# A change to a kernel

A Trainium2 kernel in raw Bass. Each change is traced through the code before it is run; then its result is given, and at the end why.

## The inputs

The reference program's inputs, by name, type and shape:

~~~text
L0_attn_a_x: float32 [16, 256, 256]
L0_attn_a_w_qkv: float32 [3072, 256]
L0_attn_a_w_o: float32 [256, 2048]
L0_attn_a_qn_g: float32 [128]
L0_attn_a_qn_b: float32 [128]
L0_attn_a_kn_g: float32 [128]
L0_attn_a_kn_b: float32 [128]
L0_attn_b_ln1_g: float32 [256]
L0_attn_b_ln1_b: float32 [256]
L0_attn_b_ln2_g: float32 [256]
L0_attn_b_ln2_b: float32 [256]
L0_attn_b_tm_decay: float32 [256]
L0_attn_b_tm_first: float32 [256]
L0_attn_b_tm_mk: float32 [1, 1, 256]
L0_attn_b_tm_mv: float32 [1, 1, 256]
L0_attn_b_tm_mr: float32 [1, 1, 256]
L0_attn_b_Wk: float32 [256, 256]
L0_attn_b_Wv: float32 [256, 256]
L0_attn_b_Wr: float32 [256, 256]
L0_attn_b_Wo: float32 [256, 256]
L0_attn_b_cm_mk: float32 [1, 1, 256]
L0_attn_b_cm_mr: float32 [1, 1, 256]
L0_attn_b_Wkey: float32 [1024, 256]
L0_attn_b_Wval: float32 [256, 1024]
L0_attn_b_Wcr: float32 [256, 256]
L0_ffn_w_gate: float32 [1024, 256]
L0_ffn_w_up: float32 [1024, 256]
L0_ffn_w_down: float32 [256, 1024]
~~~

## The kernel

This version passes the check below. Parts that the changes do not touch are left out, as marked.

~~~python
from contextlib import ExitStack
import concourse.bass as bass
from concourse import mybir
F32 = mybir.dt.float32
F32R = mybir.dt.float32r
BF16 = mybir.dt.bfloat16
ALU = mybir.AluOpType
ACT = mybir.ActivationFunctionType
AX = mybir.AxisListType
P = 128
NSEQ, SEQ, HID = 16, 256, 256
NB = SEQ // P
NK = HID // P
HEADS, KV, D = 16, 4, 128
REP = HEADS // KV
NG = KV
GW = (REP + 2) * D
QC = REP * D
FF = 1024
NF = FF // P
EPS = 1e-5
MASKED = -1e30
BANK = 512
def nth(per, i, k):
    value = i * per + k + 1
    return max(value, 1) if isinstance(value, int) else value
def products(pe, out, lhs, rhs, first, last):
    passes = ((0, 0), (0, 1), (1, 0))
    for n, (a, b) in enumerate(passes):
        mm = pe.matmul(out, lhs[a], rhs[b], start=first and n == 0, stop=last and n == 2, skip_group_check=True)
    return mm
def kernel_program(nc, x_in, w_group, w_out, qg, qb, kg, kb, cos_t, sin_t, ident_in, identb_in, mask_in,
                   w_tail, cols_in, out):
    ctx = ExitStack()
    with ctx:
        def sb(name, shape, dt=F32, c=ctx):
            return c.enter_context(nc.sbuf_tensor(name, shape, dt))
        def sem(name):
            return ctx.enter_context(nc.semaphore(name))
        x = sb("x", [P, NSEQ * NB, HID])
        ident = sb("ident", [P, P])
        banks = [ctx.enter_context(nc.psum_tensor(f"bank{n}", [P, BANK], F32)) for n in range(8)]
        x_loaded = [sem("x_first_loaded"), sem("x_rest_loaded")]
        const_loaded = sem("const_loaded")
        with ExitStack() as mem:
            attention(nc, lambda n, s, d=F32: sb(n, s, d, mem), sem, banks, x, ident, x_loaded, const_loaded,
                      x_in, w_group, w_out, qg, qb, kg, kb, cos_t, sin_t, ident_in, identb_in, mask_in)
        with ExitStack() as mem:
            tail(nc, lambda n, s, d=F32: sb(n, s, d, mem), sem, banks, x, ident, w_tail, cols_in)
        store(nc, sem, x, out)
def store(nc, sem, x, out):
    stored = sem("stored")
    with nc.Block() as block:
        @block.sync
        def _(sp):
            sp.dma_start(out.rearrange("s (b p) c -> p (s b) c", p=P), x[:, :, :]).then_inc(stored, 16)
            sp.wait_ge(stored, 16)
def attention(nc, sb, sem, banks, x, ident, x_loaded, const_loaded,
              x_in, w_group, w_out, qg, qb, kg, kb, cos_t, sin_t, ident_in, identb_in, mask_in):
# ... lines 60 to 67 stand in the diff
    bias = sb("bias", [P, 2, D])
    tabA = sb("tabA", [P, 2, NB, D])
    tabB = sb("tabB", [P, 2, NB, D])
    tabC = sb("tabC", [P, 2, NB, D])
    xhat = sb("xhat", [P, NB, HID])
    ln_stats = sb("ln_stats", [P, NB, 6])
    ln_mv = sb("ln_mv", [P, NB, 2])
# ... lines 75 to 80 stand in the diff
    ssum = sb("ssum", [P, 3, REP])
    ve = sb("ve", [P, 3, REP])
    rstd = sb("rstd", [P, 3, REP])
    qn = sb("qn", [P, 3, QC])
    m1 = sb("m1", [P, 3, QC])
    m2 = sb("m2", [P, 3, QC])
    v = [sb(f"v_{p}", [P, NG, NB, D], F32R) for p in ("hi", "lo")]
    qT = [sb(f"qT_{p}", [P, 3, QC], F32R) for p in ("hi", "lo")]
    probs = sb("probs", [P, 3, BANK])
    negmax = sb("negmax", [P, 8])
    psum_ = sb("rowsum", [P, 8])
# ... lines 92 to 94 left out
    A = banks[0:2]
    T = banks[2:5]
    S = banks[5:7]
    W = banks[7]
    UA, US = 3, 3
    UT = 8 * NG + 1
    w_loaded = [sem(f"w_loaded{n}") for n in range(6)]
    w_hi, w_free = sem("w_hi"), sem("w_free")
    tab = sem("tab")
# ... lines 104 to 121 stand in the diff
        return (t is None or 0 <= t < NG * NSEQ), (g - lag) % NG
    def step(i, g, lag):
        return (i, g - lag)
    def more(i):
        return not isinstance(i, int) or i < NSEQ - 1
    def use_qk(g): return 8 * g
    def use_p(g): return 8 * g + 3
    def use_x(): return 8 * (NG - 1) + 6
# ... lines 130 to 152 left out
    cent = sem("centred")
    with nc.Block() as block:
        @block.sync
        def _(sp):
            xv = x_in.rearrange("s (b p) c -> p (s b) c", p=P)
            sp.dma_start(x[:, 0:NB, :], xv[:, 0:NB, :]).then_inc(x_loaded[0], 16)
            for n in range(len(pieces)):
# ... lines 160 to 167 stand in the diff
                                     (bias[:, 0, :], qb.partition_broadcast(P)), (bias[:, 1, :], kb.partition_broadcast(P))):
                        sp.dma_start(dst, src).then_inc(const_loaded, 16)
                if n >= STG:
                    sp.wait_ge(w_free, n - STG + 1)
                src = w_group[a, b] if kind == "g" else w_out[:, a:a + b, :].rearrange("p h n -> p (h n)")
                sp.dma_start(piece_stage(n), src).then_inc(w_loaded[n % STG], 16)
            sp.dma_start(x[:, NB:, :], xv[:, NB:, :]).then_inc(x_loaded[1], 16)
        @block.tensor
        def _(pe):
# ... lines 177 to 183 stand in the diff
                for k in range(NK):
                    for b in range(NB):
                        mm = pe.transpose(T[xbank][:, (k * NB + b) * P:(k * NB + b + 1) * P],
                                          xhat[:, b, k * P:(k + 1) * P], ident[:, :])
                mm.then_inc(t_ready, 1)
            xbank = use_x() % 3
            def body(i, g):
                def project(u):
                    bank = A[(UA * g + u) % 2]
                    pe.wait_ge(qn_ready, nth(UA * NG, i, UA * g + u - 1))
                    if g == 0 and u == 0:
                        pe.wait_ge(t_split, nth(UT, i, 1))
# ... lines 196 to 198 left out
                    for b in ((u,) if u < 2 else (0, 1)):
                        for k in range(NK):
                            cols = slice(0, QC) if u < 2 else slice(QC, GW)
                            o = bank[:, :] if u < 2 else bank[:, b * 2 * D:(b + 1) * 2 * D]
                            mm = products(pe, o, [w[:, k, b * P:(b + 1) * P] for w in xT],
                                          [w[:, k, g, cols] for w in wg], k == 0, k == NK - 1)
                    mm.then_inc(qkv_ready, 1)
                def turn_qk():
                    ok, _ = real(i, g, 1)
                    if not ok:
# ... lines 209 to 222 stand in the diff
                    ok, _ = real(i, g, 2)
                    if not ok:
                        return skip(pe, t_ready, i, g, use_p(g), 3)
                    pe.wait_ge(p_ready, nth(NG, i, g - 2 + 1))
                    for u in range(3):
                        use = use_p(g) + u
                        pe.wait_ge(t_split, nth(UT, i, 1 + use - 2))
                        for h in range(REP):
                            src = (probs[:, 0, h * P:(h + 1) * P] if u == 0 else
# ... lines 232 to 255 stand in the diff
                        return skip(pe, t_ready, i, g, use_o(g), 2)
                    pe.wait_ge(t_split, nth(UT, i, 1 + use_p(g) + 3))
                    pe.wait_ge(v_ready, nth(NG, i, g - 2 + 1))
                    for b in range(NB):
                        use = use_o(g) + b
                        pe.wait_ge(t_split, nth(UT, i, 1 + use - 2))
                        for kb_ in range(b + 1):
                            mm = products(pe, T[use % 3][:, :], [w[:, gv, kb_, :] for w in v],
                                          [w[:, b + kb_, :, :].rearrange("p h q -> p (h q)") for w in pT],
                                          kb_ == 0, kb_ == b)
                        mm.then_inc(t_ready, 1)
                def project_out():
                    ok, go = real(i, g, 3)
                    if not ok:
                        return
                    pe.wait_ge(t_split, nth(UT, i, 1 + (use_o(g - 1) + 2 if g else use_o(NG - 1) + 2 - UT)))
                    if go == 0:
                        if isinstance(i, int) and i == 0:
                            pe.wait_ge(w_free, len(pieces))
                        pe.wait_ge(wo_added, nth(1, i, 0 if g == 3 else -1))
                    for b in range(NB):
                        for h in range(REP):
                            mm = products(pe, W[:, b * HID:(b + 1) * HID], [w[:, b, h, :] for w in oT],
                                          [w[:, go * REP + h, :] for w in wo],
                                          go == 0 and b == 0 and h == 0, go == NG - 1 and h == REP - 1)
                    if go == NG - 1:
                        mm.then_inc(wo_ready, 1)
                new = not isinstance(i, int) or i < NSEQ
                if new:
                    project(0)
# ... lines 286 to 297 stand in the diff
                turn_x(i + 1 if more(i) else i)
            run(pe, body, begin)
        @block.scalar
        def _(act):
            def begin():
                for s in (sq_ready, qn_ready, v_hi, t_hi, s_exp):
                    act.sem_inc(s, 1)
                for n in range(len(pieces)):
# ... lines 306 to 309 left out
                    if n == 2 * NG - 1:
                        split_hi(0, 0, xT[0][:, :, :].rearrange("p k n -> p (k n)"), xb)
            xb = use_x() % 3
            def split_hi(i, count, dst, bank, width=BANK):
                act.wait_ge(t_ready, nth(UT, i, count + 1))
                act.copy(dst, T[bank][:, 0:width]).then_inc(t_hi, 1)
# ... lines 316 to 337 stand in the diff
                        a = act.activation(qn[:, u, h * D:(h + 1) * D], bank[:, at:at + D], ACT.Copy,
                                           scale=rstd[:, u, h:h + 1])
                    a.then_inc(qn_ready, 1)
                def hi_qk():
                    if not real(i, g, 1)[0]:
                        return skip(act, t_hi, i, g, use_qk(g), 3)
                    act.wait_ge(s_ready, nth(US * NG, i, US * (g - 1)))
                    for u in range(3):
                        w = QC if u < 2 else NB * P
                        split_hi(i, 1 + use_qk(g) + u, qT[0][:, u, 0:w], (use_qk(g) + u) % 3, w)
                def hi_probs():
                    if not real(i, g, 2)[0]:
# ... lines 350 to 368 stand in the diff
                    for b in range(NB):
                        split_hi(i, 1 + use_o(g) + b, oT[0][:, b, :, :].rearrange("p h q -> p (h q)"), (use_o(g) + b) % 3)
                new = not isinstance(i, int) or i < NSEQ
                if new:
                    square(0)
                    square(1)
                hi_qk()
# ... lines 376 to 397 stand in the diff
                pool.tensor_tensor(ln_rstd[:, :], ln_ve[:, :], half[:, 0:NB], ALU.pow).then_inc(ln_r, 1)
# ... lines 399 to 410 stand in the diff
                    if u < 2:
                        b = tabB[:, 0, u:u + 1, :].rearrange("p o (s d) -> p o s d", s=2).broadcast_to([P, n, 2, D // 2])
                    else:
                        b = tabB[:, 1, :, :].rearrange("p b (s d) -> p b s d", s=2)
                    pool.tensor_tensor(o[:, :, ::-1, :], q, b, ALU.mult).then_inc(m2_ready, 1)
                if new:
                    power(0)
                    power(1)
                    if g == 0 and isinstance(i, int):
                        pool.wait_ge(tab, 6)
# ... lines 421 to 424 left out
                    if g == 2:
                        if more(i):
                            ln_power(i + 1)
            run(pool, body, begin)
# ... lines 429 to 435 stand in the diff
                ln_apply(0)
                for n in range(len(pieces)):
                    dve.wait_ge(w_loaded[n % STG], 16 * (n // STG + 1))
                    st = piece_stage(n)
                    if pieces[n][0] == "g":
                        heads = st.rearrange("p (h d) -> p h d", d=D)[:, 0:REP + 1, :]
                        dve.tensor_reduce(csum[:, :], heads, AX.X, ALU.add).then_inc(cent, 1)
                        dve.wait_ge(cent, 2 * n + 1)
                        dve.scalar_tensor_tensor(heads, csum[:, :].unsqueeze(2).broadcast_to([P, REP + 1, D]), -1.0 / D,
                                                 heads, ALU.mult, ALU.add).then_inc(cent, 1)
                    dve.wait_ge(w_hi, n + 1)
                    dve.tensor_tensor(piece_ap(n, 1), st, piece_ap(n, 0).bitcast(F32), ALU.subtract).then_inc(w_free, 1)
                    if n == 2 * NG - 1:
                        split_lo(0, 0, xT[0][:, :, :].rearrange("p k n -> p (k n)"),
# ... lines 450 to 462 stand in the diff
                        dve.wait_ge(tab, 8)
                    dve.scalar_tensor_tensor(m1[:, 0, 0:NB * D].rearrange("p (b d) -> p b d", b=NB), sin[:, :, :], s, b,
                                             ALU.mult, ALU.mult).then_inc(tab, 1)
                    dve.wait_ge(tab, 7 + 2 * w)
                    for half_ in range(2):
                        lo, hi = half_ * D // 2, (1 - half_) * D // 2
# ... lines 469 to 471 left out
                    i_.then_inc(tab, 1)
                dve.wait_ge(tab, 10)
            def ln_stat(i):
                if isinstance(i, int) and i < 2:
                    dve.wait_ge(x_loaded[i], 16)
                for b in range(NB):
                    xb = x[:, bass.ds(i * NB + b, 1), :].rearrange("p o c -> p (o c)")
                    a = dve.bn_stats(ln_stats[:, b, :], xb)
                a.then_inc(ln_s, 1)
                dve.wait_ge(ln_s, nth(1, i, 1))
# ... lines 482 to 486 left out
                dve.tensor_scalar(ln_ve[:, :], ln_mv[:, :, 1], EPS, None, ALU.add).then_inc(ln_v, 1)
            def ln_apply(i):
                dve.wait_ge(ln_r, nth(1, i, 1))
                for b in range(NB):
                    xb = x[:, bass.ds(i * NB + b, 1), :].rearrange("p o c -> p (o c)")
                    a = dve.tensor_scalar(xhat[:, b, :], xb, ln_mv[:, b, 0:1], ln_rstd[:, b:b + 1], ALU.subtract, ALU.mult)
                a.then_inc(ln_x, 1)
            def split_lo(i, count, hi, lo, bank, width=BANK):
                dve.wait_ge(t_hi, nth(UT, i, count + 1))
# ... lines 496 to 509 stand in the diff
                    n = REP if u < 2 else NB
# ... lines 511 to 516 stand in the diff
                    dve.tensor_tensor(v[1][:, g, :, :], kv[:, :, 1, :], v[0][:, g, :, :].bitcast(F32),
                                      ALU.subtract).then_inc(v_ready, 1)
                def lo_qk():
                    if not real(i, g, 1)[0]:
                        return skip(dve, t_split, i, g, use_qk(g), 3)
# ... lines 522 to 524 left out
                def lo_probs():
                    if not real(i, g, 2)[0]:
                        return skip(dve, t_split, i, g, use_p(g), 3)
                    for u in range(3):
                        split_lo(i, 1 + use_p(g) + u, pT[0][:, u, :, :].rearrange("p h q -> p (h q)"),
                                 pT[1][:, u, :, :].rearrange("p h q -> p (h q)"), (use_p(g) + u) % 3)
                def lo_o():
                    if not real(i, g, 2)[0]:
                        return skip(dve, t_split, i, g, use_o(g), 2)
# ... lines 534 to 579 stand in the diff
                    if more(i):
                        ln_apply(i + 1)
                    if not isinstance(i, int) or i >= 1:
                        dve.wait_ge(wo_ready, nth(1, i, 0))
                        xb = x[:, bass.ds((i - 1) * NB, NB), :].rearrange("p b c -> p (b c)")
                        dve.tensor_tensor(xb, W[:, :], xb, ALU.add).then_inc(wo_added, 1)
            run(dve, body, begin)
PW = 2 * BANK
# ... lines 588 to 591 left out
def norm_state(sb, sem, name):
    return {
        "stats": sb(f"{name}_stats", [P, NB, 6]), "mv": sb(f"{name}_mv", [P, NB, 2]), "ve": sb(f"{name}_ve", [P, NB]),
        "rstd": sb(f"{name}_rstd", [P, NB]), "spare": sb(f"{name}_spare", [P, 1]),
        "stats_made": sem(f"{name}_stats_made"), "aggregated": sem(f"{name}_aggregated"),
        "var_ready": sem(f"{name}_var_ready"), "rstd_ready": sem(f"{name}_rstd_ready"), "normed": sem(f"{name}_normed"),
    }
def ffn_state(sb, sem, n, banks):
    state = {
        "acc": banks[0], "G": banks[1:3], "norm": norm_state(sb, sem, f"f{n}"), "xhat": sb(f"f{n}_xhat", [P, NB, HID]),
        "xT": [sb(f"f{n}_xT_{p}", [P, NK, SEQ], F32R) for p in ("hi", "lo")],
# ... lines 603 to 605 left out
    for name in ("x_turned", "x_hi", "x_split", "added", "gate_up", "tanh", "gated", "h_ready", "h_hi", "h_split", "down"):
        state[name if name not in ("tanh", "x_hi", "h_hi") else name + "_ready"] = sem(f"f{n}_{name}")
    return state
def tail(nc, sb, sem, banks, x, ident, w_tail, cols_in):
    wt = [sb(f"wt_{p}", [P, NP2, PW], F32R) for p in ("hi", "lo")]
    flat = [w[:, :, :].rearrange("p a b -> p (a b)") for w in wt]
    def weights(piece, chunks, width, skip=0):
        at = piece * PW + skip
# ... lines 614 to 624 left out
    f1, f2 = ffn_state(sb, sem, 1, banks[0:3]), ffn_state(sb, sem, 2, banks[3:6])
    R = banks[6:8]
    rn = norm_state(sb, sem, "r")
# ... lines 628 to 641 left out
    (turned, h_ready, diffed, mixed, mix_hi, mix_split, proj, first, floored, exped, recip, av, wkv, rtanh, o_ready, o_hi,
     o_split, oproj, y_added, xy_added, key, ktanh, s_ready, s_hi, s_split, cr, ctanh, val, u_ready, x_added) = (
        sem(f"r_{n}") for n in names)
    w_loaded = [sem(f"w2_loaded{n}") for n in range(ST)]
    w_hi, w_free, cols_loaded, made, made_h = (sem(n) for n in ("w2_hi", "w2_free", "cols_loaded", "made2", "made_h"))
# ... lines 647 to 686 left out
    with nc.Block() as block:
        @block.sync
        def _(sp):
# ... lines 690 to 696 left out
        def _(pe):
            for s in (turned, proj, oproj, key, cr, val, *(f[n] for f in (f1, f2) for n in ("x_turned", "gate_up", "down"))):
                pe.sem_inc(s, 1)
            def turn(src, bank):
                for k in range(NK):
                    for b in range(NB):
                        mm = pe.transpose(bank[:, (k * NB + b) * P:(k * NB + b + 1) * P],
# ... lines 704 to 711 left out
            def ffn_block(f, j, t):
                if t < NF:
# ... lines 714 to 718 left out
                    bank = f["G"][t % 2]
                    for n, w in enumerate((w_gate, w_up)):
                        for k in range(NK):
                            mm = products(pe, bank[:, n * SEQ:(n + 1) * SEQ], [p[:, k, t * P:(t + 1) * P] for p in w],
                                          [p[:, k, :] for p in f["xT"]], k == 0, k == NK - 1)
                    mm.then_inc(f["gate_up"], 1)
                if t >= 2:
                    d = t - 2
                    pe.wait_ge(f["h_split"], nth(NF, j, d + 1))
                    for b in range(NB):
                        mm = products(pe, f["acc"][:, b * HID:(b + 1) * HID], [p[:, d % 2, b * P:(b + 1) * P] for p in f["hs"]],
# ... lines 730 to 733 left out
            def rwkv(j, n):
                def bank(use):
# ... lines 736 to 741 left out
                if n in (5, 6, 7):
# ... lines 743 to 745 left out
                    for c in range(NK):
                        for k in range(NK):
                            mm = products(pe, o[:, c * SEQ:(c + 1) * SEQ], [p[:, k, c * P:(c + 1) * P] for p in w_proj[m]],
                                          [p[:, k, :] for p in mixs[m]], k == 0, k == NK - 1)
                    mm.then_inc(proj, 1)
                if n == 10:
                    pe.wait_ge(o_split, nth(1, j, 1))
                    o = bank(4)
                    for b in range(NB):
                        for k in range(NK):
                            mm = products(pe, o[:, b * HID:(b + 1) * HID], [p[:, k, b * P:(b + 1) * P] for p in mixs[2]],
# ... lines 757 to 761 left out
                if n in (14, 15, 16, 17):
# ... lines 763 to 766 left out
                    for e in range(2):
                        for k in range(NK):
                            mm = products(pe, o[:, e * SEQ:(e + 1) * SEQ],
# ... lines 770 to 772 left out
                if n == 18:
                    pe.wait_ge(mix_split, nth(5, j, 5))
                    o = bank(10)
                    for b in range(NB):
                        for k in range(NK):
                            mm = products(pe, o[:, b * HID:(b + 1) * HID], [p[:, k, b * P:(b + 1) * P] for p in mixs[1]],
                                          [p[:, k, :] for p in w_cr], k == 0, k == NK - 1)
                    mm.then_inc(cr, 1)
                if n == 19:
                    o = bank(11)
                    for q in range(4):
                        pe.wait_ge(s_split, nth(4, j, q + 1))
                        for c in (2 * q, 2 * q + 1):
                            for b in range(NB):
                                mm = products(pe, o[:, b * HID:(b + 1) * HID], [p[:, c, b * P:(b + 1) * P] for p in ss],
# ... lines 788 to 890 left out
                pool.sem_inc(s["rstd_ready"], 1)
# ... lines 892 to 904 left out
        def _(dve):
# ... lines 906 to 932 left out
                dve.tensor_scalar(s["ve"][:, :], s["mv"][:, :, 1], EPS, None, ALU.add).then_inc(s["var_ready"], 1)
# ... lines 934 to 948 left out
                    dve.tensor_tensor(f["xT"][1][:, :, :].rearrange("p k n -> p (k n)"), f["acc"][:, :],
                                      f["xT"][0][:, :, :].rearrange("p k n -> p (k n)").bitcast(F32),
                                      ALU.subtract).then_inc(f["x_split"], 1)
# ... lines 952 to 966 left out
            def rwkv(j, n):
# ... lines 968 to 980 left out
                def difference(c):
                    dve.wait_ge(h_ready, nth(2, j, c + 1))
                    dve.tensor_tensor(diff, hT[:, :, 1:SEQ + 1], hT[:, :, 0:SEQ], ALU.subtract).then_inc(diffed, 1)
# ... lines 984 to 1006 left out
                if n == 6:
                    dve.wait_ge(first, nth(1, j, 1))
                    dve.tensor_scalar(e2[:, :, :], e2[:, :, :], PP0, 0.0, ALU.subtract, ALU.min).then_inc(floored, 1)
                if n == 7:
# ... lines 1011 to 1014 left out
                    dve.tensor_tensor(e2[:, :, :].rearrange("p a b -> p (a b)"), R[0][:, :],
                                      e2[:, :, :].rearrange("p a b -> p (a b)"), ALU.mult).then_inc(av, 1)
                    dve.wait_ge(av, nth(1, j, 1))
                    dve.tensor_tensor(ri[:, :, :], e2[:, :, :], ri[:, :, :], ALU.mult).then_inc(wkv, 1)
                if n == 8:
# ... lines 1020 to 1022 left out
                    dve.scalar_tensor_tensor(mixf[:, 1, :, :], th[:, :, :], 1.0, ri[:, :, :], ALU.add,
                                             ALU.mult).then_inc(o_ready, 1)
# ... lines 1025 to 1028 left out
                if n == 10:
                    dve.wait_ge(oproj, nth(1, j, 1))
                    yf = y[:, :, :].rearrange("p b c -> p (b c)")
                    dve.tensor_tensor(yf, R[0][:, :], yf, ALU.add).then_inc(y_added, 1)
                    dve.wait_ge(y_added, nth(1, j, 1))
                    measure(rn, 3, j, 2, lambda b: y[:, b, :])
                    dve.tensor_tensor(rows(j, 0, NB), yf, rows(j, 0, NB), ALU.add).then_inc(xy_added, 1)
# ... lines 1036 to 1044 left out
                if 14 <= n <= 17:
# ... lines 1046 to 1051 left out
                    dve.scalar_tensor_tensor(mixf[:, q % 2, :, :], th[:, :, :], 1.0,
                                             R[q % 2][:, :].rearrange("p (a b) -> p a b", a=2), ALU.add,
                                             ALU.mult).then_inc(s_ready, 1)
# ... lines 1055 to 1059 left out
                if n == 19:
# ... lines 1061 to 1063 left out
                    dve.scalar_tensor_tensor(mixf[:, 0, :, :].rearrange("p a b -> p (a b)"),
                                             th[:, :, :].rearrange("p a b -> p (a b)"), 1.0, R[1][:, :], ALU.add,
                                             ALU.mult).then_inc(u_ready, 1)
                    dve.wait_ge(u_ready, nth(1, j, 1))
                    dve.tensor_tensor(rows(j, 0, NB), mixf[:, 0, :, :].rearrange("p a b -> p (a b)"), rows(j, 0, NB),
                                      ALU.add).then_inc(x_added, 1)
# ... lines 1070 to 1072 left out
def kernel(**inp):
# ... lines 1074 to 1086 left out
    cos, sin = np.cos(ang), np.sin(ang)
    tri = np.where(np.arange(P)[None, :] > np.arange(P)[:, None], np.float32(MASKED), np.float32(0.0))
# ... lines 1089 to 1092 left out
    w_tail = np.concatenate([turned("L0_ffn_w_gate", NK), turned("L0_ffn_w_up", NK), turned("L0_ffn_w_down", NF),
                             turned(b + "Wkey", NK), turned(b + "Wval", NF), turned(b + "Wk", NK), turned(b + "Wv", NK),
                             turned(b + "Wr", NK), turned(b + "Wo", NK), turned(b + "Wcr", NK),
                             np.zeros((P, BANK), np.float32)], 1).reshape(P, NP2, PW)
    cols_in = np.stack([a[b + n].reshape(NK, P).T for n in
                        ("ln1_g", "ln1_b", "ln2_g", "ln2_b", "tm_first", "tm_mk", "tm_mv", "tm_mr", "cm_mk", "cm_mr")], 1)
    arrays = {
        "w_tail": w_tail, "cols_in": cols_in,
        "x_in": a["L0_attn_a_x"], "w_group": w_group, "w_out": w_out,
# ... lines 1102 to 1108 stand in the diff
    aps = [nc.dram_tensor(n, arrays[n].shape, mb.dt.from_np(arrays[n].dtype), kind="ExternalInput").ap() for n in _INS]
    out = nc.dram_tensor("out", (NSEQ, SEQ, HID), mb.dt.float32, kind="ExternalOutput").ap()
    kernel_program(nc, *aps, out)
    r = run_bass_kernel_spmd(nc, [arrays], core_ids=[0])
    return r.results[0]["out"]
~~~

## The check

Each version is built for the chip and then run in the instruction-level simulator with its race detector on. The run must end, and the outputs must be finite and agree with the reference within bounds. A version can fail by a data race, a semaphore race, a deadlock, NaN or inf, wrong values, a read of memory that it has not written, or a refusal by the build. The simulator fills memory that was never written with NaN and refuses most reads of bytes that still belong to an earlier tile.

## Change 1, to the kernel above

~~~diff
--- before.py
+++ after.py
@@ -60,8 +60,7 @@
     wg = [sb(f"wg_{p}", [P, NK, NG, GW], F32R) for p in ("hi", "lo")]
     wo = [sb(f"wo_{p}", [P, HEADS, HID], F32R) for p in ("hi", "lo")]
     identb = sb("identb", [P, P], BF16)
-    mask0 = sb("mask0", [P, REP, P], BF16)
-    mask1 = sb("mask1", [P, 2, NB, P], BF16)
+    mask = sb("mask", [P, P], BF16)
     cos = sb("cos", [P, NB, D])
     sin = sb("sin", [P, NB, D])
     gain = sb("gain", [P, 2, D])
@@ -75,6 +74,7 @@
     ln_ve = sb("ln_ve", [P, NB])
     ln_rstd = sb("ln_rstd", [P, NB])
     spare = sb("spare", [P, 1])
+    deps = sb("deps", [P, REP])
     half = sb("half", [P, 8])
     xT = [sb(f"xT_{p}", [P, NK, SEQ], F32R) for p in ("hi", "lo")]
     sq = sb("sq", [P, 3, QC])
@@ -104,18 +104,18 @@
     const_made = sem("const_made")
     ln_s, ln_a = sem("ln_stats_made"), sem("ln_aggregated")
     ln_v, ln_r, ln_x = sem("ln_var_ready"), sem("ln_rstd_ready"), sem("xhat_ready")
-    qkv_ready, sq_ready, sum_ready, var_ready = sem("qkv_ready"), sem("sq_ready"), sem("sum_ready"), sem("var_ready")
+    qkv_ready, sq_ready, var_ready = sem("qkv_ready"), sem("sq_ready"), sem("var_ready")
     rstd_ready, qn_ready, m1_ready, m2_ready = sem("rstd_ready"), sem("qn_ready"), sem("m1_ready"), sem("m2_ready")
+    rot_ready = sem("rotated")
     v_hi, v_ready = sem("v_hi_ready"), sem("v_ready")
     t_ready, t_hi, t_split = sem("t_ready"), sem("t_hi"), sem("t_split")
     s_ready, s_max, s_exp = sem("s_ready"), sem("s_max_ready"), sem("s_exp_ready")
     r_ready, p_ready = sem("rinv_ready"), sem("probs_ready")
     wo_ready, wo_added = sem("wo_ready"), sem("wo_added")
     def skip(eng, s, i, g, use, n):
-        if isinstance(i, int) and i == NSEQ:
-            if g > 1:
-                return
-            eng.wait_ge(s, nth(UT, i, 1 + use))
+        if i == NSEQ and g > 1:
+            return
+        eng.wait_ge(s, nth(UT, i, 1 + use))
         eng.sem_inc(s, n)
     def real(i, g, lag):
         t = None if not isinstance(i, int) else NG * i + g - lag
@@ -160,8 +160,7 @@
                 kind, a, b = pieces[n]
                 if n == 2:
                     for dst, src in ((ident[:, :], ident_in), (identb[:, :], identb_in),
-                                     (mask0[:, :, :], mask_in[:, None, NB - 1, :].to_broadcast([P, REP, P])),
-                                     (mask1[:, 0, :, :], mask_in), (mask1[:, 1, :, :], mask_in),
+                                     (mask[:, :], mask_in),
                                      (cos[:, :, :], cos_t.rearrange("(b p) d -> p b d", p=P)),
                                      (sin[:, :, :], sin_t.rearrange("(b p) d -> p b d", p=P)),
                                      (gain[:, 0, :], qg.partition_broadcast(P)), (gain[:, 1, :], kg.partition_broadcast(P)),
@@ -177,7 +176,7 @@
             def begin():
                 for s in (qkv_ready, t_ready, s_ready, wo_ready):
                     pe.sem_inc(s, 1)
-                pe.wait_ge(const_loaded, 11 * 16)
+                pe.wait_ge(const_loaded, 9 * 16)
                 turn_x(0)
             def turn_x(i):
                 pe.wait_ge(ln_x, nth(1, i, 1))
@@ -209,14 +208,13 @@
                         return skip(pe, t_ready, i, g, use_qk(g), 3)
                     for u in range(3):
                         use = use_qk(g) + u
-                        pe.wait_ge(m1_ready, nth(UA * NG, i, UA * (g - 1) + u + 1))
-                        pe.wait_ge(m2_ready, nth(UA * NG, i, UA * (g - 1) + u + 1))
+                        pe.wait_ge(rot_ready, nth(UA * NG, i, UA * (g - 1) + u + 1))
                         pe.wait_ge(t_split, nth(UT, i, 1 + use - 2))
                         for h in range(REP if u < 2 else NB):
                             o = T[use % 3][:, h * P:(h + 1) * P]
                             c = tabC[:, 0, u, :] if u < 2 else tabC[:, 1, h, :]
-                            for n, src in enumerate((m1[:, u, h * D:(h + 1) * D], m2[:, u, h * D:(h + 1) * D], c)):
-                                mm = pe.matmul(o, src, ident[:, :], is_transpose=True, start=n == 0, stop=n == 2,
+                            for n, src in enumerate((m1[:, u, h * D:(h + 1) * D], c)):
+                                mm = pe.matmul(o, src, ident[:, :], is_transpose=True, start=n == 0, stop=n == 1,
                                                skip_group_check=True)
                         mm.then_inc(t_ready, 1)
                 def turn_probs():
@@ -232,24 +230,21 @@
                                    probs[:, 1 + h // 2, (h % 2) * SEQ + (u - 1) * P:(h % 2) * SEQ + u * P])
                             mm = pe.transpose(T[use % 3][:, h * P:(h + 1) * P], src, ident[:, :])
                         mm.then_inc(t_ready, 1)
-                def scores():
-                    ok, _ = real(i, g, 1)
-                    if not ok:
+                def scores(u):
+                    if not real(i, g, 1)[0]:
                         return
-                    pe.wait_ge(t_split, nth(UT, i, 1 + use_qk(g) + 3))
-                    for u in range(3):
-                        bank = S[(US * (g - 1) + u) % 2]
-                        pe.wait_ge(s_exp, nth(US * NG, i, US * (g - 1) + u - 1))
-                        m = mask0[:, :, :].rearrange("p h k -> p (h k)") if u == 0 else \
-                            mask1[:, :, :, :].rearrange("p h b k -> p (h b k)")
-                        pe.matmul(bank[:, :], identb[:, :], m, start=True, stop=False, skip_group_check=True)
-                        for h in (range(REP) if u == 0 else range(2)):
-                            keys = P if u == 0 else SEQ
-                            hq = h if u == 0 else 2 * (u - 1) + h
-                            mm = products(pe, bank[:, h * keys:(h + 1) * keys],
-                                          [w[:, min(u, 1), hq * P:(hq + 1) * P] for w in qT],
-                                          [w[:, 2, 0:keys] for w in qT], False, True)
-                        mm.then_inc(s_ready, 1)
+                    if u == 0:
+                        pe.wait_ge(t_split, nth(UT, i, 1 + use_qk(g) + 3))
+                    bank = S[(US * (g - 1) + u) % 2]
+                    pe.wait_ge(s_exp, nth(US * NG, i, US * (g - 1) + u - 1))
+                    keys, heads = (P, range(REP)) if u == 0 else (SEQ, range(2 * u - 2, 2 * u))
+                    for n, h in enumerate(heads):
+                        o = bank[:, n * keys:(n + 1) * keys]
+                        products(pe, o, [w[:, min(u, 1), h * P:(h + 1) * P] for w in qT],
+                                 [w[:, 2, 0:keys] for w in qT], True, False)
+                        mm = pe.matmul(o[:, keys - P:keys], identb[:, :], mask[:, :], start=False, stop=True,
+                                       skip_group_check=True)
+                    mm.then_inc(s_ready, 1)
                 def sums():
                     ok, gv = real(i, g, 2)
                     if not ok:
@@ -286,12 +281,14 @@
                     project(1)
                 turn_qk()
                 project_out()
+                turn_probs()
+                scores(0)
+                scores(1)
                 if new:
                     project(2)
-                turn_probs()
                 if g == NG - 1:
                     turn_x_next(i)
-                scores()
+                scores(2)
                 sums()
             def turn_x_next(i):
                 pe.wait_ge(t_split, nth(UT, i, 1 + use_x() - 2))
@@ -316,22 +313,24 @@
             def body(i, g):
                 def square(u):
                     act.wait_ge(qkv_ready, nth(UA * NG, i, UA * g + u + 1))
-                    act.wait_ge(sum_ready, nth(UA * NG, i, UA * (g - 1) + u + 1))
+                    act.wait_ge(rstd_ready, nth(UA * NG, i, UA * (g - 1) + u + 1))
                     if isinstance(i, int) and i == 0 and g == 0 and u == 0:
                         act.wait_ge(w_free, len(pieces))
                     bank = A[(UA * g + u) % 2]
-                    if u < 2:
-                        act.activation(sq[:, u, :], bank[:, :], ACT.Square).then_inc(sq_ready, 1)
-                    else:
+                    for h in range(REP if u < 2 else NB):
+                        at = h * D if u < 2 else h * 2 * D
+                        a = act.activation(sq[:, u, h * D:(h + 1) * D], bank[:, at:at + D], ACT.Square,
+                                           accum_out=ssum[:, u, h:h + 1])
+                    a.then_inc(sq_ready, 1)
+                    if u == 2:
                         kv = bank[:, :].rearrange("p (b s d) -> p b s d", b=NB, s=2)
-                        act.activation(sq[:, u, 0:NB * D].rearrange("p (b d) -> p b d", b=NB), kv[:, :, 0, :],
-                                       ACT.Square).then_inc(sq_ready, 1)
                         act.wait_ge(t_ready, nth(UT, i, 1 + 8 * g - 8))
                         act.copy(v[0][:, g, :, :], kv[:, :, 1, :]).then_inc(v_hi, 1)
                 def normalise(u):
+                    if u == 2:
+                        act.wait_ge(v_ready, nth(NG, i, g + 1))
                     act.wait_ge(rstd_ready, nth(UA * NG, i, UA * g + u + 1))
-                    act.wait_ge(m1_ready, nth(UA * NG, i, UA * (g - 1) + u + 1))
-                    act.wait_ge(m2_ready, nth(UA * NG, i, UA * (g - 1) + u + 1))
+                    act.wait_ge(rot_ready, nth(UA * NG, i, UA * (g - 1) + u + 1))
                     bank = A[(UA * g + u) % 2]
                     for h in range(REP if u < 2 else NB):
                         at = h * D if u < 2 else h * 2 * D
@@ -350,19 +349,19 @@
                         return skip(act, t_hi, i, g, use_p(g), 3)
                     for u in range(3):
                         split_hi(i, 1 + use_p(g) + u, pT[0][:, u, :, :].rearrange("p h q -> p (h q)"), (use_p(g) + u) % 3)
-                def exps():
+                def exps(u):
                     if not real(i, g, 1)[0]:
                         return
-                    act.wait_ge(t_ready, nth(UT, i, 1 + use_p(g) + 3))
-                    for u in range(3):
-                        act.wait_ge(s_max, nth(US * NG, i, US * (g - 1) + u + 1))
-                        bank = S[(US * (g - 1) + u) % 2]
-                        keys, n = (P, REP) if u == 0 else (SEQ, 2)
-                        for h in range(n):
-                            r = h if u == 0 else 2 + 2 * u + h
-                            a = act.activation(probs[:, u, h * keys:(h + 1) * keys], bank[:, h * keys:(h + 1) * keys],
-                                               ACT.Exp, bias=negmax[:, r:r + 1], accum_out=psum_[:, r:r + 1])
-                        a.then_inc(s_exp, 1)
+                    if u == 0:
+                        act.wait_ge(t_ready, nth(UT, i, 1 + use_p(g) + 3))
+                    act.wait_ge(s_max, nth(US * NG, i, US * (g - 1) + u + 1))
+                    bank = S[(US * (g - 1) + u) % 2]
+                    keys, n = (P, REP) if u == 0 else (SEQ, 2)
+                    for h in range(n):
+                        r = h if u == 0 else 2 + 2 * u + h
+                        a = act.activation(probs[:, u, h * keys:(h + 1) * keys], bank[:, h * keys:(h + 1) * keys],
+                                           ACT.Exp, bias=negmax[:, r:r + 1], accum_out=psum_[:, r:r + 1])
+                    a.then_inc(s_exp, 1)
                 def hi_o():
                     if not real(i, g, 2)[0]:
                         return skip(act, t_hi, i, g, use_o(g), 2)
@@ -376,22 +375,26 @@
                 if new:
                     normalise(0)
                     normalise(1)
+                hi_probs()
+                exps(0)
+                exps(1)
+                if new:
                     square(2)
-                hi_probs()
+                if g == NG - 1:
+                    split_hi(i, 1 + use_x(), xT[0][:, :, :].rearrange("p k n -> p (k n)"), xb)
+                exps(2)
                 if new:
                     normalise(2)
-                if g == NG - 1:
-                    split_hi(i, 1 + use_x(), xT[0][:, :, :].rearrange("p k n -> p (k n)"), xb)
-                exps()
                 hi_o()
             run(act, body, begin)
         @block.gpsimd
         def _(pool):
             def begin():
-                for s in (rstd_ready, m2_ready, ln_r):
+                for s in (rstd_ready, m2_ready, ln_r, var_ready):
                     pool.sem_inc(s, 1)
                 pool.memset(half[:, :], -0.5).then_inc(const_made, 1)
-                pool.wait_ge(const_made, 1)
+                pool.memset(deps[:, :], D * EPS).then_inc(const_made, 1)
+                pool.wait_ge(const_made, 2)
                 ln_power(0)
             def ln_power(i):
                 pool.wait_ge(ln_v, nth(1, i, 1))
@@ -399,12 +402,14 @@
             def body(i, g):
                 new = not isinstance(i, int) or i < NSEQ
                 def power(u):
+                    n = REP if u < 2 else NB
+                    pool.wait_ge(sq_ready, nth(UA * NG, i, UA * g + u + 1))
+                    pool.tensor_tensor(ve[:, u, 0:n], ssum[:, u, 0:n], deps[:, 0:n], ALU.add).then_inc(var_ready, 1)
                     pool.wait_ge(var_ready, nth(UA * NG, i, UA * g + u + 1))
-                    n = REP if u < 2 else NB
                     pool.tensor_tensor(rstd[:, u, 0:n], ve[:, u, 0:n], half[:, 0:n], ALU.pow).then_inc(rstd_ready, 1)
                 def second(u):
                     pool.wait_ge(qn_ready, nth(UA * NG, i, UA * g + u + 1))
-                    pool.wait_ge(t_ready, nth(UT, i, 1 + use_qk(g) - 8 + u + 1 - (g == 0)))
+                    pool.wait_ge(rot_ready, nth(UA * NG, i, UA * (g - 1) + u + 1))
                     n = REP if u < 2 else NB
                     q = qn[:, u, 0:n * D].rearrange("p (h s d) -> p h s d", s=2, d=D // 2)
                     o = m2[:, u, 0:n * D].rearrange("p (h s d) -> p h s d", s=2, d=D // 2)
@@ -429,7 +434,7 @@
         @block.vector
         def _(dve):
             def begin():
-                for s in (sum_ready, var_ready, m1_ready, v_ready, t_split, s_max, r_ready, p_ready, wo_added, ln_s,
+                for s in (m1_ready, rot_ready, v_ready, t_split, s_max, r_ready, p_ready, wo_added, ln_s,
                           ln_a, ln_v, ln_x):
                     dve.sem_inc(s, 1)
                 ln_stat(0)
@@ -450,13 +455,13 @@
                                  xT[1][:, :, :].rearrange("p k n -> p (k n)"), use_x() % 3)
                         tables()
             def tables():
-                dve.wait_ge(const_loaded, 11 * 16)
-                for w, s in ((0, float(D) ** -0.5), (1, 1.0)):
+                dve.wait_ge(const_loaded, 9 * 16)
+                for w, s in ((0, 1.0), (1, float(D) ** 0.5)):
                     g = gain[:, w:w + 1, :].broadcast_to([P, NB, D])
                     b = bias[:, w:w + 1, :].broadcast_to([P, NB, D])
                     dve.scalar_tensor_tensor(tabA[:, w, :, :], cos[:, :, :], s, g, ALU.mult, ALU.mult).then_inc(tab, 1)
                     dve.scalar_tensor_tensor(tabB[:, w, :, :], sin[:, :, :], s, g, ALU.mult, ALU.mult).then_inc(tab, 1)
-                    dve.scalar_tensor_tensor(tabC[:, w, :, :], cos[:, :, :], s, b, ALU.mult, ALU.mult).then_inc(tab, 1)
+                    dve.scalar_tensor_tensor(tabC[:, w, :, :], cos[:, :, :], s * float(D) ** -0.5, b, ALU.mult, ALU.mult).then_inc(tab, 1)
                 for w, s in ((0, float(D) ** -0.5), (1, 1.0)):
                     b = bias[:, w:w + 1, :].broadcast_to([P, NB, D])
                     if w:
@@ -496,14 +501,6 @@
                 dve.tensor_tensor(lo, T[bank][:, 0:width], hi.bitcast(F32), ALU.subtract).then_inc(t_split, 1)
             def body(i, g):
                 new = not isinstance(i, int) or i < NSEQ
-                def variance(u):
-                    n = REP if u < 2 else NB
-                    dve.wait_ge(sq_ready, nth(UA * NG, i, UA * g + u + 1))
-                    dve.tensor_reduce(ssum[:, u, 0:n], sq[:, u, 0:n * D].rearrange("p (h d) -> p h d", d=D), AX.X,
-                                      ALU.add).then_inc(sum_ready, 1)
-                    dve.wait_ge(sum_ready, nth(UA * NG, i, UA * g + u + 1))
-                    dve.wait_ge(rstd_ready, nth(UA * NG, i, UA * (g - 1) + u + 1))
-                    dve.tensor_scalar(ve[:, u, 0:n], ssum[:, u, 0:n], 1.0 / D, EPS, ALU.mult, ALU.add).then_inc(var_ready, 1)
                 def first(u):
                     dve.wait_ge(qn_ready, nth(UA * NG, i, UA * g + u + 1))
                     dve.wait_ge(t_ready, nth(UT, i, 1 + use_qk(g) - 8 + u + 1 - (g == 0)))
@@ -511,6 +508,11 @@
                     a = tabA[:, 0, u:u + 1, :].broadcast_to([P, n, D]) if u < 2 else tabA[:, 1, :, :]
                     dve.tensor_tensor(m1[:, u, 0:n * D].rearrange("p (h d) -> p h d", d=D),
                                       qn[:, u, 0:n * D].rearrange("p (h d) -> p h d", d=D), a, ALU.mult).then_inc(m1_ready, 1)
+                def rotate(u):
+                    dve.wait_ge(m1_ready, nth(UA * NG, i, UA * g + u + 1))
+                    dve.wait_ge(m2_ready, nth(UA * NG, i, UA * g + u + 1))
+                    n = QC if u < 2 else NB * D
+                    dve.tensor_tensor(m1[:, u, 0:n], m1[:, u, 0:n], m2[:, u, 0:n], ALU.add).then_inc(rot_ready, 1)
                 def lo_v():
                     dve.wait_ge(v_hi, nth(NG, i, g + 1))
                     kv = A[(UA * g + 2) % 2][:, :].rearrange("p (b s d) -> p b s d", b=NB, s=2)
@@ -534,46 +536,48 @@
                     for b in range(NB):
                         split_lo(i, 1 + use_o(g) + b, oT[0][:, b, :, :].rearrange("p h q -> p (h q)"),
                                  oT[1][:, b, :, :].rearrange("p h q -> p (h q)"), (use_o(g) + b) % 3)
-                def maxima():
+                def maxima(u):
                     if not real(i, g, 1)[0]:
                         return
-                    for u in range(3):
-                        dve.wait_ge(s_ready, nth(US * NG, i, US * (g - 1) + u + 1))
-                        dve.wait_ge(s_exp, nth(US * NG, i, US * (g - 2) + u + 1))
-                        n = REP if u == 0 else 2
-                        r = 0 if u == 0 else 2 + 2 * u
-                        dve.tensor_reduce(negmax[:, r:r + n], S[(US * (g - 1) + u) % 2][:, :].rearrange("p (h k) -> p h k", h=n),
-                                          AX.X, ALU.max, negate=True).then_inc(s_max, 1)
+                    dve.wait_ge(s_ready, nth(US * NG, i, US * (g - 1) + u + 1))
+                    dve.wait_ge(s_exp, nth(US * NG, i, US * (g - 2) + u + 1))
+                    n = REP if u == 0 else 2
+                    r = 0 if u == 0 else 2 + 2 * u
+                    dve.tensor_reduce(negmax[:, r:r + n], S[(US * (g - 1) + u) % 2][:, :].rearrange("p (h k) -> p h k", h=n),
+                                      AX.X, ALU.max, negate=True).then_inc(s_max, 1)
                 def norm():
-                    if not real(i, g, 1)[0]:
+                    if not real(i, g, 2)[0]:
                         return
-                    dve.wait_ge(s_exp, nth(US * NG, i, US * g))
+                    dve.wait_ge(s_exp, nth(US * NG, i, US * (g - 1)))
                     dve.reciprocal(rinv[:, :], psum_[:, :]).then_inc(r_ready, 1)
-                    dve.wait_ge(r_ready, nth(NG, i, g))
+                    dve.wait_ge(r_ready, nth(NG, i, g - 1))
                     for u in range(3):
                         n = REP if u == 0 else 2
                         r = 0 if u == 0 else 2 + 2 * u
                         pr = probs[:, u, :].rearrange("p (h k) -> p h k", h=n)
                         a = dve.tensor_tensor(pr, pr, rinv[:, r:r + n].unsqueeze(2).broadcast_to([P, n, BANK // n]), ALU.mult)
                     a.then_inc(p_ready, 1)
-                if new:
-                    variance(0)
-                    variance(1)
+                norm()
                 lo_qk()
                 if new:
                     first(0)
                     first(1)
+                lo_probs()
+                maxima(0)
+                maxima(1)
+                if new:
+                    rotate(0)
+                    rotate(1)
                     lo_v()
-                    variance(2)
-                lo_probs()
-                if new:
-                    first(2)
                 if g == NG - 1:
                     split_lo(i, 1 + use_x(), xT[0][:, :, :].rearrange("p k n -> p (k n)"),
                              xT[1][:, :, :].rearrange("p k n -> p (k n)"), use_x() % 3)
-                maxima()
+                maxima(2)
+                if new:
+                    first(2)
                 lo_o()
-                norm()
+                if new:
+                    rotate(2)
                 if g == 1 and more(i):
                     ln_stat(i + 1)
                 if g == 2:
@@ -1102,7 +1106,7 @@
         "qg": a["L0_attn_a_qn_g"], "qb": a["L0_attn_a_qn_b"], "kg": a["L0_attn_a_kn_g"], "kb": a["L0_attn_a_kn_b"],
         "cos_t": np.concatenate([cos, cos], 1), "sin_t": np.concatenate([sin, -sin], 1),
         "ident_in": np.eye(P, dtype=np.float32), "identb_in": np.eye(P, dtype=ml_dtypes.bfloat16),
-        "mask_in": np.stack([np.zeros((P, P), np.float32), tri], 1).astype(ml_dtypes.bfloat16),
+        "mask_in": tri.astype(ml_dtypes.bfloat16),
     }
     nc = bacc.Bacc("TRN2", target_bir_lowering=False, num_devices=1)
     arrays = {n: np.ascontiguousarray(arrays[n]) for n in _INS}
~~~

### Trace

1. Hunks in order.
 - `mask0`/`mask1` become one `mask` [P,P] BF16; `deps` [P,REP] is new.
 - `sum_ready` goes and `rot_ready` arrives; `skip` now always waits before it increments.
 - The constant DMAs drop to fewer transfers, with waits at `9 * 16`.
 - `turn_qk` transposes `m1` and `c` only.
 - `scores(u)` puts the mask after the products, with a start per head, and the PE order changes.
 - `square` uses `accum_out` into `ssum`; `normalise` waits change; `exps(u)` is split out and the ACT order changes.
 - Pool computes `ve`; `second` waits on `rot_ready`.
 - DVE loses `variance` and gains `rotate`; `norm` moves to lag 2; table scales change.
 - `mask_in` becomes `tri`.

2. Constants. The transfers are ident, identb, mask, cos, sin, two gains and two biases, which is 9. Both waits use 144. `mask_in` is (128,128), its DRAM tensor takes that shape from `arrays`, and `mask[:, :]` matches. All of `mask` is written before PE leaves `begin`. Space shrinks: `deps` adds 16 bytes a partition, and the masks fall from 2048 bytes to 256.

3. Does the new wait in `skip` block its own engine? The value is `i*33 + use + 2`. PE at i=0, g=0: the initial increment plus `turn_x(0)` give `t_ready`=2, the qk skip waits for 2 and goes to 5, the probs skip waits for 5 and goes to 8, and the sums skip (use 6) waits for 8 and goes to 10. At g=1 the real uses 8 to 10 give 13, which the probs skip asks for. `t_hi` and `t_split` start at 2 after the x split in `begin`. At i=16, g=1 the qk skip asks for 528+10, the count after use 7. The body of `use_o` is left out, but 33 uses with x at 30 fit 8g+6, plus one at g=3. Every skip meets its own count.

4. Mask order and PSUM bits. Does `start=True` per head destroy an earlier head? The Trainium skill's PSUM page says such a matmul clears bits over bank and quadrants, not data. Head 0 receives three products and its mask matmul before head 1 starts, so nothing accumulates into head 0 later. The mask lands on `o[:, keys-P:keys]`: columns 0:128 for u=0 and the last 128 of 256 for u=1,2. `identb.T @ mask` gives rows by query and columns by key, as `tri` has. Heads are 0..3, then 0,1, then 2,3, matching `probs[:, 1 + h // 2, ...]`.

5. Scaling. `ve` = sum + D*EPS, so `rstd` is the true value times D^-0.5. The q table factor 1 gives the required D^-0.5, and the k factor D^0.5 gives 1. `tabC` has D^-0.5 and 1, and the unchanged sine-bias loop uses the same pair. `m1` and `m2` share one layout, since `m2` is already written with halves reversed, so their sum followed by one transpose equals the old accumulated pair. Both remaining inputs are fp32; the no-accumulate rule covers 1- and 2-byte transposes. Values agree up to rounding.

6. Pool power chain. `square` writes `ssum`, its last activation increments `sq_ready`, and Pool waits for exactly that. `var_ready` starts at 1 on Pool, and group 0, u=0 waits for 2, which its own add supplies. `deps` and `half` are ready after `const_made`=2. Rewriting `ssum` waits `rstd_ready` for the same u of the last group: 3(g-1)+u+2, the pow's count. Rewriting `ve` follows through the new `sq_ready`. Pool touches no PSUM; `ssum`, `deps` and `ve` are SBUF.

7. Can `rstd` be overwritten early? ACT runs `square(u)` of group g after `normalise` of g-1, as ScalarE's queue is FIFO, and Pool waits for `sq_ready`. Ordered.

8. Rotation. `rotate(u)` waits for m1 and m2 counts of (g,u), both producers. PE waits for `rot_ready` of g-1. `second(u)` waits for `rot_ready` of g-1 before rewriting `m2`. `first(u)` has an old wait one step weak: 8g-8+u+3 names the preceding transpose. Does it overwrite `m1` under PE? `lo_qk` precedes it on DVE and waits `t_hi` for all three uses of this step, which ACT raises only after `t_ready`; the transposes are done. `normalise` rewriting `qn` waits for `rot_ready`, implying both readers finished.

9. The removed `variance(2)` used to hold ACT behind `lo_v`. Both engines read A bank (3g+2)%2. Now `normalise(2)` waits `v_ready` at 4i+g+2, which `lo_v` gives. PE's next write to that bank is `project(1)` of the next step, waiting for index 3g+2 of `qn_ready`, so also behind `lo_v`. `lo_v` itself waits `v_hi`, after the squares and copy. No bank conflict.

10. `norm` at lag 2. At i=0, g=2 it waits `s_exp` ≥4, which is 1 plus three, then `r_ready` ≥2, and raises `p_ready` to 2; `turn_probs` asks for 2. At i=16, g=1 it handles group 63. `exps(0)` rewrites `probs` and `psum_` after `t_ready` of use_p+2, hence after `p_ready` and the reciprocal. `maxima(u)` rewrites `negmax` after the exps of g-2.

11. S banks. `scores(2)` waits for count 3(g-1)+2, given by `exps(0)` in the same step. `exps(u)` waits `s_max` of its own bank. DVE on bank 1 with ACT on bank 0 is disjoint. `hi_qk` rewrites `qT` after all three scores of the last step.

12. Is there a cycle in the new orders? PE: qk, out, probs, scores 0,1, project 2, x, scores 2, sums. ACT: qk, normalise 0,1, probs, exps 0,1, square 2, x, exps 2, normalise 2, o. DVE: norm, qk, first 0,1, probs, maxima 0,1, rotate 0,1, v, x, maxima 2, first 2, o, rotate 2. `scores(2)` needs `exps(0)`, which needs `maxima(0)`: all earlier. `project(2)` needs `normalise(0)`. `square(2)` needs `project(2)`. `lo_v` needs `square(2)`. `maxima(2)` follows, then `exps(2)`, then `normalise(2)`. The Pool lines after the tab wait are left out; either placement of `power(2)` between the seconds stays acyclic, since `square(2)` needs only `maxima(1)`, before `rotate`. The use orders qk, probs, x, o agree on three engines.

13. T banks and x. PE waits for the split three uses back. `xT` is rewritten only after `turn_x`, issued behind `project(2)`; the skill says matmuls complete in order. `v` slots keep the `t_ready` wait, whose 33i+8g-6 is the finish of that slot's sums for g=2,3 and at or beyond it for g=0,1.

14. Weighing. No fault was met. The riskiest new access is `normalise(2)` sharing its A bank with `lo_v`, closed by `act.wait_ge(v_ready, nth(NG, i, g + 1))`. Leftover risk is the unprinted Pool order. A pass is expected.

Verdict before the run: it passes the check (chance of passing: 88 in 100).

### Result

The version passed the check.

## Why change 1 passed

A near version read memory that it had not written, or went out of bounds:

~~~text
RuntimeError: Attempt to read data for psum tensor bank3 (id: 4) accessed memory that's partially uninitialized
~~~

From that version to this one (the hunks that bear on the fault; 10 others are left out):

~~~diff
--- before.py
+++ after.py
@@ -113,8 +114,7 @@
     wo_ready, wo_added = sem("wo_ready"), sem("wo_added")
     def skip(eng, s, i, g, use, n):
-        if isinstance(i, int) and i == NSEQ:
-            if g > 1:
-                return
-            eng.wait_ge(s, nth(UT, i, 1 + use))
+        if i == NSEQ and g > 1:
+            return
+        eng.wait_ge(s, nth(UT, i, 1 + use))
         eng.sem_inc(s, n)
     def real(i, g, lag):
~~~

The place that the near version points to is the handoff of the T banks through `t_ready`, where a skipped stage raises the same counter that real transposes raise.

At i=0, g=1, `turn_qk` is real. Its uses 8, 9 and 10 go to T[2], T[0] and T[1], and T[1] is `bank3`. The counter stands at 10, and ACT reads the three at 11, 12 and 13. The new order puts `turn_probs` right behind, since `project_out` returns without work. It is a skip that adds 3.

The near version's `skip` did that without a wait for every i below NSEQ; its stage order is not printed and is taken to be the new one. The Trainium skill's PSUM page says a sequencer-only semaphore op can fire while a matmul is still in flight. So 10 could become 13 early, and a read of T[1] finds a bank that its first transposes have not yet filled. That matches the message on `bank3`; the reader is likely ACT's `split_hi` for use 10.

Here `eng.wait_ge(s, nth(UT, i, 1 + use))` asks for 13 first, and only the transposes bring the count there.

The kernel before the change also lacked the wait. There `project(2)` stood between. It waits for `qn_ready` of `normalise(0)`, which ACT issues after `hi_qk`, whose waits need all three transposes.

The rule comes from the code's counts and that page. The other hunks of the near diff are not printed, so they cannot be judged here.

The trace in hindsight. The forecast was right. Step 3 decided it in part: its counts 2, 5, 8, 10 and 13 recount correctly. It asked only whether the new wait could block its engine, not what the wait prevents, so the real risk was closed in numbers but never named. Step 14 named `normalise(2)` and `lo_v` as the riskiest access; that pair is real and closed by `v_ready`.



Steps 3, 8 and 12 rested partly on left-out lines: the body of `use_o`, the body of `lo_qk` and the Pool order. The pass settles, for the simulator, the doubt about the Pool order and about a cycle. Nothing about the chip was run.

To carry over. When a reordering puts a bare semaphore increment for a skipped stage directly behind real work counted on the same semaphore, check that the increment first waits for the count that work must reach.
